# A change to a kernel

A Trainium2 kernel in raw Bass. Each change is traced through the code before it is run; then its result is given, and at the end why.

## The inputs

The reference program's inputs, by name, type and shape:

~~~text
x: float32 [1, 2048, 256]
ctx_768: float32 [1, 1601, 192]
g_xattn: float32 [1]
g_ffn: float32 [1]
L0_xattn_Wq: float32 [256, 256]
L0_xattn_bq: float32 [256]
L0_xattn_Wk: float32 [192, 256]
L0_xattn_bk: float32 [256]
L0_xattn_Wv: float32 [192, 256]
L0_xattn_bv: float32 [256]
L0_xattn_Wo: float32 [256, 256]
L0_xattn_bo: float32 [256]
L0_ffn_router_W: float32 [2, 256, 6]
L0_ffn_router_b: float32 [2, 6]
L0_ffn_gate_bias: float32 [2, 6]
L0_ffn_exp_Wup: float32 [6, 256, 256]
L0_ffn_exp_bup: float32 [6, 256]
L0_ffn_exp_Wg: float32 [6, 256, 256]
L0_ffn_exp_bg: float32 [6, 256]
L0_ffn_exp_Wdown: float32 [6, 256, 256]
L0_ffn_exp_bdown: float32 [6, 256]
L0_ffn_share_Wup: float32 [256, 512]
L0_ffn_share_bup: float32 [512]
L0_ffn_share_Wg: float32 [256, 256]
L0_ffn_share_bg: float32 [256]
L0_ffn_share_Wdown: float32 [256, 256]
L0_ffn_share_bdown: float32 [256]
L0_ffn_norm_w: float32 [2, 256]
~~~

## The kernel

This version passes the check below. Parts that the changes do not touch are left out, as marked.

~~~python
from contextlib import ExitStack
import numpy as np
import concourse.bass as bass
from concourse import mybir
F32 = mybir.dt.float32
F32R = mybir.dt.float32r
ALU = mybir.AluOpType
ACT = mybir.ActivationFunctionType
AX = mybir.AxisListType
P = 128
D = 256
C = D // P
NTOK = 2048
TILES = NTOK // P
GROUP = 512
NG = NTOK // GROUP
TG = GROUP // P
DC = 192
HC = DC // 2
KEYS = 1601
KPAD = KEYS + 1
KB = (KEYS + P - 1) // P
KROWS = [min(P, KEYS - b * P) for b in range(KB)]
SB = [(0, 512), (512, 1024), (1024, 1536), (1536, KPAD)]
TGRP = [range(0, 4), range(4, 8), range(8, 12), range(12, 13)]
NE = 6
ROUNDS = 2
UNITS = 2 + NE
GROUPS = ROUNDS * NG
SCALE = 1.0 / float(np.sqrt(D // 8))
LN_EPS = 1e-5
RMS_EPS = 1e-6
NW = 22
BQ, BK, BV, BU = 0, 2, 4, 6
BG = BU + 2 * UNITS
BDN = BG + 2 * UNITS
NWC = BDN + 2
NCOL = NWC + 2 * GROUPS
R_BO, R_RB = 0, D
R_GB = R_RB + NE * GROUPS
R_G = R_GB + NE * GROUPS
NROW = R_G + 2
W_HI, W_LO, W_HI2 = 0, 32, 64
def up_index(k):
    return k if k < 2 else 4 + 3 * (k - 2)
def gate_index(k):
    return 2 if k < 2 else 5 + 3 * (k - 2)
def down_index(k):
    return 3 if k < 2 else 6 + 3 * (k - 2)
def wait(eng, sem, value):
    if isinstance(value, int) and value <= 0:
        return
    eng.wait_ge(sem, value)
def build(nc, x, ctxT, w_att, w_ffn, cols, rows, w_router, b_down, out):
    with ExitStack() as ctx:
        base = nc.sbuf_base
        place = [(base + 31) // 32 * 32]
        def at(name, shape, dt, offset):
            return nc.alloc_sbuf_tensor_at(name, shape, dt, offset=offset)
        def sb(name, shape, dt=F32):
            size = 4 * int(np.prod(shape[1:]))
            t = at(name, shape, dt, place[0])
            place[0] += (size + 31) // 32 * 32
            return t
        sems = {}
        def sem(name):
            sems[name] = ctx.enter_context(nc.semaphore(name))
            return sems[name]
        colp = sb("colp", [P, NCOL])
        rowp = sb("rowp", [P, NROW])
        ident = sb("ident", [P, P])
        onesr = sb("onesr", [P, P], F32R)
        pick = sb("pick", [P, NE, P], F32R)
        tanh_g = sb("tanh_g", [P, 2])
        bdn2 = sb("bdn2", [P, 2])
        bd = sb("bd", [P, D], F32R)
        wr_hi = sb("wr_hi", [P, GROUPS, C, NE], F32R)
        wr_lo = sb("wr_lo", [P, GROUPS, C, NE], F32R)
        half = sb("half", [P, 1])
        tri = sb("tri", [P, NE, NE])
        wp = sb("wp", [P, TG, P])
        x2 = sb("x2", [P, TILES, D])
# ... lines 83 to 139 left out
        xs_lo = sb("xs_lo", [P, C, GROUP], F32R)
        h32 = sb("h32", [P, 2, C, GROUP])
        h_hi = sb("h_hi", [P, 2, C, GROUP], F32R)
        h_lo = sb("h_lo", [P, 2, C, GROUP], F32R)
        sg = sb("sg", [P, C, GROUP])
        aa = sb("aa", [P, C, GROUP])
        as0 = sb("as0", [P, C, GROUP])
        a_hi = sb("a_hi", [P, 2, C, GROUP], F32R)
        a_lo = sb("a_lo", [P, 2, C, GROUP], F32R)
        ms = sb("ms", [P, GROUP])
        wT = sb("wT", [P, GROUP], F32R)
        sq = sb("sq", [P, GROUP])
        sq_hi = sb("sq_hi", [P, GROUP], F32R)
        sq_lo = sb("sq_lo", [P, GROUP], F32R)
        assert place[0] <= end_a, (place[0], end_a)
        ps = ctx.enter_context(nc.psum_tensor("ps", [P, 8, 512], F32))
        ld_cols, ld_rows, ld_wa, ld_small = sem("ld_cols"), sem("ld_rows"), sem("ld_wa"), sem("ld_small")
        ld_y = [sem(f"ld_y{b}") for b in range(4)]
        ld_x = [sem(f"ld_x{g}") for g in range(NG)]
        ld_w, out_done = sem("ld_w"), sem("out_done")
        zeroed, const, tg_done, ones_done = sem("zeroed"), sem("const"), sem("tg_done"), sem("ones_done")
# ... lines 161 to 171 left out
        o_mm, o_inv, o_sc, o_x2, o_keep, o_bn, o_ag, o_var, o_rs, o_n = (sem(n) for n in (
            "o_mm", "o_inv", "o_sc", "o_x2", "o_keep", "o_bn", "o_ag", "o_var", "o_rs", "o_n"))
        n_mm, n_act = sem("n_mm"), sem("n_act")
        xs_act, xs_pool = sem("xs_act"), sem("xs_pool")
        u_mm, u_act, u_dve = sem("u_mm"), sem("u_act"), sem("u_dve")
        g_mm, g_act = sem("g_mm"), sem("g_act")
        a_mul, a_fin, a_split_hi, a_split_lo = sem("a_mul"), sem("a_fin"), sem("a_split_hi"), sem("a_split_lo")
        b_mm, d_mm = sem("b_mm"), sem("d_mm")
        r_mm, r_dve, r_tanh, r_chain, r_ready, wT_mm, wT_act = (sem(n) for n in (
            "r_mm", "r_dve", "r_tanh", "r_chain", "r_ready", "wT_mm", "wT_act"))
        y_dve, sq_act, sqh_act, sq_pool, ss_mm, ms_dve, ms_pool, y_norm = (sem(n) for n in (
            "y_dve", "sq_act", "sqh_act", "sq_pool", "ss_mm", "ms_dve", "ms_pool", "y_norm"))
        f_mm, f_dve = sem("f_mm"), sem("f_dve")
        def f(ap):
            return ap.bitcast(F32)
        SCORE = [0, 1, 2, 3]
        TBANK = [4, 5]
        OBANK, XBANK = 6, 7
        HB, GB, YB, BB, RB = [0, 1], [2, 3], [4, 5], 6, 7
        kv_jobs = [(e, b) for e in range(C) for b in range(4)]
        KV = 2 * len(kv_jobs)
# ... lines 193 to 204 left out
        def bank_of(*job):
            return order[job] % 8
        def bank_free(eng, *job):
            before = [u for u in users[order[job] % 8] if u[0] < order[job]]
            if before:
                eng.wait_ge(before[-1][1], before[-1][2])
        block = ctx.enter_context(nc.Block())
        @block.sync
        def _(sp):
            sp.dma_start(wa_raw[:], w_att).then_inc(ld_wa, 16)
            for b, (lo, hi) in enumerate(SB):
                hi = min(hi, KEYS)
                sp.dma_start(y_raw[:, :, lo:hi], ctxT[:, :, lo:hi]).then_inc(ld_y[b], 16)
            sp.dma_start(colp[:], cols).then_inc(ld_cols, 16)
            xt = x.rearrange("(t p) d -> p t d", p=P)
            for g in range(NG):
                sp.dma_start(x2[:, TG * g:TG * g + TG, :], xt[:, TG * g:TG * g + TG, :]).then_inc(ld_x[g], 16)
            sp.dma_start(rowp[:], rows.broadcast_to([P, NROW])).then_inc(ld_rows, 16)
            sp.dma_start(wr_raw[:], w_router).then_inc(ld_small, 16)
            sp.wait_ge(zeroed, 1)
            for p0 in (W_HI, W_LO, W_HI2):
                sp.dma_start(bd_raw[p0:p0 + NE, :], b_down).then_inc(ld_small, 16)
            sp.dma_start(stage[:], w_ffn[:, 0, :]).then_inc(ld_w, 16)
            with sp.Fori(1, NW) as m:
                sp.wait_ge(w_done, m)
                sp.dma_start(stage[:], w_ffn[:, bass.ds(m, 1), :].rearrange("p a n -> p (a n)")).then_inc(ld_w, 16)
            ot = out.rearrange("(t p) d -> p t d", p=P)
            for g in range(NG):
                sp.wait_ge(f_dve, TG * (g + 1))
                sp.dma_start(ot[:, TG * g:TG * g + TG, :], x2[:, TG * g:TG * g + TG, :]).then_inc(out_done, 16)
            sp.wait_ge(out_done, 16 * NG)
        @block.gpsimd
        def _(pool):
# ... lines 238 to 259 left out
            wr = "p u c e -> p (u c e)"
            nc.gpsimd.tensor_copy(wr_hi[:].rearrange(wr), wr_raw[:]).then_inc(wh_done, 1)
            nc.gpsimd.tensor_copy(bd_hi[:], bd_raw[:]).then_inc(wh_done, 1)
            pool.wait_ge(wh_done, 4)
            nc.gpsimd.tensor_tensor(wr_lo[:].rearrange(wr), wr_raw[:], f(wr_hi[:]).rearrange(wr), ALU.subtract).then_inc(const, 1)
            nc.gpsimd.tensor_copy(bd[0:W_HI2, :], f(bd_hi[0:W_HI2, :])).then_inc(const, 1)
            pool.wait_ge(const, 5)
            nc.gpsimd.tensor_tensor(bd[W_HI2:P, :], bd_raw[W_HI2:P, :], f(bd_hi[W_HI2:P, :]), ALU.subtract).then_inc(const, 1)
            pool.wait_ge(const, 6)
            pool.wait_ge(vo_mm, KB)
            def attention_rstd(t):
                pool.wait_ge(o_var, t + 1)
                nc.gpsimd.tensor_tensor(rstd[:, bass.ds(t, 1)], var[:, bass.ds(t, 1)], half[:], ALU.pow).then_inc(o_rs, 1)
            def split_weight(m):
                pool.wait_ge(ld_w, 16 * (m + 1))
                nc.gpsimd.tensor_copy(w_hi[:, bass.ds(m, 1), :].rearrange("p a n -> p (a n)"), stage[:]).then_inc(wh_done, 1)
                pool.wait_ge(wh_done, m + 5)
                nc.gpsimd.tensor_tensor(w_lo[:, bass.ds(m, 1), :].rearrange("p a n -> p (a n)"), stage[:],
                                        f(w_hi[:, bass.ds(m, 1), :]).rearrange("p a n -> p (a n)"),
                                        ALU.subtract).then_inc(w_done, 1)
            for m in range(NW - TILES):
                split_weight(m)
# ... lines 282 to 284 left out
            def split_input(u):
                lo = (u % NG) * GROUP
                pool.wait_ge(xs_act, u + 1)
                nc.gpsimd.tensor_tensor(xs_lo[:], state[:, :, bass.ds(lo, GROUP)], f(xs_hi[:]),
                                        ALU.subtract).then_inc(xs_pool, 1)
            def norm(u):
                for c in range(C):
                    pool.wait_ge(sqh_act, C * u + c + 1)
                    nc.gpsimd.tensor_tensor(sq_lo[:], sq[:], f(sq_hi[:]), ALU.subtract).then_inc(sq_pool, 1)
                pool.wait_ge(ms_dve, u + 1)
                nc.gpsimd.tensor_tensor(ms[:], ms[:], half[:].broadcast_to([P, GROUP]), ALU.pow).then_inc(ms_pool, 1)
            split_input(0)
            split_input(1)
            with pool.Fori(1, GROUPS - 1) as u:
                norm(u - 1)
                split_input(u + 1)
            norm(GROUPS - 2)
            norm(GROUPS - 1)
        @block.scalar
        def _(act):
            act.wait_ge(ld_wa, 16)
            for m in (0, 1):
                nc.scalar.copy(wa_hi[0:HC, m, :], wa_raw[0:HC, m, :]).then_inc(wa_split_hi, 1)
            act.wait_ge(zeroed, 2)
            for b, (lo, hi) in enumerate(SB):
                act.wait_ge(ld_y[b], 16)
                nc.scalar.copy(y_hi[:, :, lo:hi], y_raw[:, :, lo:hi]).then_inc(y_split_hi, 1)
            act.wait_ge(ld_rows, 16)
            nc.scalar.activation(tanh_g[:], rowp[:, R_G:R_G + 2], ACT.Tanh).then_inc(tg_done, 1)
            act.wait_ge(ld_cols, 16)
            nc.scalar.activation(bdn2[:], colp[:, BDN:BDN + 2], ACT.Copy, scale=2.0).then_inc(tg_done, 1)
            for which, dst, bias in ((0, k_hi, BK), (1, vT_hi, BV)):
                for j, (e, b) in enumerate(kv_jobs):
# ... lines 318 to 320 left out
                    nc.scalar.activation(dst[:, e, lo:hi], ps[:, bank_of("kv", j), 0:hi - lo], ACT.Identity,
                                         bias=colp[:, bias + e:bias + e + 1]).then_inc(kv_act, 1)
            for g in range(NG):
                for c in range(C):
                    act.wait_ge(lnT_mm, C * g + c + 1)
                    nc.scalar.copy(ln_hi[:, c, :], ps[:, bank_of("T", g, c), :]).then_inc(lnT_act, 1)
                for e in range(C):
                    act.wait_ge(q_mm, C * g + e + 1)
                    nc.scalar.activation(state[:, e, GROUP * g:GROUP * g + GROUP], ps[:, bank_of("Q", g, e), :],
                                         ACT.Identity, bias=colp[:, BQ + e:BQ + e + 1]).then_inc(q_act, 1)
            def exponent(t):
                act.wait_ge(s_neg, t + 1)
                wait(act, t_mm, 4 * t)
                nc.scalar.activation(prob[:, 0:KEYS], ps[:, 0:4, :].rearrange("p b n -> p (b n)")[:, 0:KEYS], ACT.Exp,
                                     bias=negm[:, 0:1], scale=SCALE,
                                     accum_out=rsum[:, bass.ds(t, 1)]).then_inc(s_exp, 1)
            def high_halves(t):
                for i, grp in enumerate(TGRP):
                    act.wait_ge(t_mm, 4 * t + i + 1)
                    n, k0 = len(grp) * P, grp[0] * P
                    rows = KROWS[grp[0]]
                    nc.scalar.copy(pT_hi[0:rows, k0:k0 + n], ps[0:rows, TBANK[i % 2], 0:n]).then_inc(t_act, 1)
            def to_state(t):
                act.wait_ge(n_mm, t + 1)
                nc.scalar.copy(state[:, :, bass.ds(t * P, P)],
                               ps[:, XBANK, 0:D].rearrange("p (c n) -> p c n", c=C)).then_inc(n_act, 1)
            act.wait_ge(vo_mm, KB)
            act.wait_ge(vo_lo, KB)
# ... lines 349 to 352 left out
            with act.Fori(1, TILES - 1) as t:
                high_halves(t)
                to_state(t - 1)
                exponent(t + 1)
            high_halves(TILES - 1)
            to_state(TILES - 2)
            to_state(TILES - 1)
            def input_high(u):
                wait(act, u_mm, 2 * UNITS * u)
                wait(act, y_norm, C * (u - 1))
                nc.scalar.copy(xs_hi[:], state[:, :, bass.ds((u % NG) * GROUP, GROUP)]).then_inc(xs_act, 1)
            def after_up(u, k):
                for c in range(C):
                    n = 2 * UNITS * u + 2 * k + c
                    act.wait_ge(u_mm, n + 1)
                    wait(act, a_mul, n + 1 - 4)
                    wait(act, g_mm, 2 * UNITS * u + 2 * (k - 2) + 2)
                    bias = colp[:, BU + 2 * k + c:BU + 2 * k + c + 1]
                    nc.scalar.activation(h32[:, k % 2, c, :], ps[:, HB[c], :], ACT.Identity, bias=bias).then_inc(u_act, 1)
                    nc.scalar.activation(h_hi[:, k % 2, c, :], ps[:, HB[c], :], ACT.Identity, bias=bias).then_inc(u_act, 1)
            def after_gate(u, k):
                for c in range(C):
                    n = 2 * UNITS * u + 2 * k + c
                    act.wait_ge(g_mm, n + 1)
                    wait(act, a_mul, n + 1 - 2)
                    nc.scalar.activation(sg[:, c, :], ps[:, GB[c], :], ACT.Silu,
                                         bias=colp[:, BG + 2 * k + c:BG + 2 * k + c + 1]).then_inc(g_act, 1)
            def square(u, c):
                act.wait_ge(y_dve, C * u + c + 1)
                wait(act, ss_mm, C * u + c)
                nc.scalar.activation(sq[:], state[:, c, bass.ds((u % NG) * GROUP, GROUP)], ACT.Square).then_inc(sq_act, 1)
                act.wait_ge(sq_act, C * u + c + 1)
                nc.scalar.copy(sq_hi[:], sq[:]).then_inc(sqh_act, 1)
            def group(u, first=False, last=False):
                for k in range(UNITS):
                    if k < UNITS - 1:
                        after_up(u, k + 1)
                    elif not last:
                        after_up(u + 1, 0)
                    after_gate(u, k)
                    if k == 0:
                        act.wait_ge(r_tanh, 2 * u + 1)
                        nc.scalar.activation(rt_w[:], rt_w[:], ACT.Tanh, scale=0.5).then_inc(r_tanh, 1)
                    if k == 1:
                        act.wait_ge(wT_mm, u + 1)
                        wait(act, d_mm, 7 * u)
                        nc.scalar.copy(wT[:], ps[:, RB, :]).then_inc(wT_act, 1)
                    if k in (1, 2) and not first:
                        square(u - 1, k - 1)
                    if k == UNITS - 2 and not last:
                        input_high(u + 1)
            act.wait_ge(o_mm, TILES)
            act.wait_ge(n_mm, TILES)
            act.wait_ge(w_done, NW)
            input_high(0)
            after_up(0, 0)
            group(0, first=True)
            with act.Fori(1, GROUPS - 1) as u:
                group(u)
            group(GROUPS - 1, last=True)
            for c in range(C):
                square(GROUPS - 1, c)
        @block.vector
        def _(dve):
            dve.wait_ge(const, 3)
            dve.wait_ge(zeroed, 5)
            nc.vector.tensor_scalar(onesr[:], wp[:, 0, :], 1.0, None, ALU.add).then_inc(ones_done, 1)
            for e in range(NE):
                nc.vector.tensor_scalar(pick[:, e, :], wp[:, 0, :], ident[:, W_HI + e:W_HI + e + 1],
                                        ident[:, W_LO + e:W_LO + e + 1], ALU.add, ALU.add).then_inc(ones_done, 1)
            for m in (0, 1):
                dve.wait_ge(wa_split_hi, m + 1)
                nc.vector.tensor_tensor(wa_lo[0:HC, m, :], wa_raw[0:HC, m, :], f(wa_hi[0:HC, m, :]),
                                        ALU.subtract).then_inc(wa_split_lo, 1)
            for b, (lo, hi) in enumerate(SB):
                dve.wait_ge(y_split_hi, b + 1)
                nc.vector.tensor_tensor(y_lo[:, :, lo:hi], y_raw[:, :, lo:hi], f(y_hi[:, :, lo:hi]),
                                        ALU.subtract).then_inc(y_split_lo, 1)
            def stats(g):
                dve.wait_ge(ld_x[g], 16)
                for t in range(TG * g, TG * g + TG):
                    nc.vector.bn_stats(bn6[:, t, :], x2[:, t, :]).then_inc(ln_st, 1)
                dve.wait_ge(ln_st, TG * (g + 1))
                for t in range(TG * g, TG * g + TG):
                    nc.vector.bn_aggr(mv[:, t, :], bn6[:, t, :]).then_inc(ln_ag, 1)
                dve.wait_ge(ln_ag, TG * (g + 1))
                nc.vector.tensor_scalar(var[:, TG * g:TG * g + TG], mv[:, TG * g:TG * g + TG, 1], LN_EPS, None,
                                        ALU.add).then_inc(ln_var, 1)
            def kv_low(which, dst, src_hi, bias):
                for j, (e, b) in enumerate(kv_jobs):
                    j += which * len(kv_jobs)
                    lo, hi = SB[b]
                    dve.wait_ge(kv_act, j + 1)
                    nc.vector.scalar_tensor_tensor(out=dst[:, e, lo:hi], in0=ps[:, bank_of("kv", j), 0:hi - lo],
                                                   scalar=colp[:, bias + e:bias + e + 1], in1=f(src_hi[:, e, lo:hi]),
                                                   op0=ALU.add, op1=ALU.subtract).then_inc(kv_dve, 1)
            dve.wait_ge(ld_cols, 16)
            kv_low(0, k_lo, k_hi, BK)
# ... lines 451 to 467 left out
            for b in range(KB):
# ... lines 469 to 471 left out
                nc.vector.tensor_tensor(vo[0:r, b % 2, :], ps[0:r, bank_of("V", b), 0:D], rowp[0:r, R_BO:R_BO + D],
                                        ALU.add).then_inc(vo_add, 1)
                dve.wait_ge(vo_add, b + 1)
                nc.vector.tensor_copy(v_hi[0:r, b, :], vo[0:r, b % 2, :]).then_inc(vo_hi, 1)
                dve.wait_ge(vo_hi, b + 1)
                nc.vector.tensor_tensor(v_lo[0:r, b, :], vo[0:r, b % 2, :], f(v_hi[0:r, b, :]),
                                        ALU.subtract).then_inc(vo_lo, 1)
            def split_q(t):
                wait(dve, s_mm, 4 * t)
                nc.vector.tensor_copy(q_hi[:], state[:, :, bass.ds(t * P, P)]).then_inc(qs_hi, 1)
                dve.wait_ge(qs_hi, t + 1)
                nc.vector.tensor_tensor(q_lo[:], state[:, :, bass.ds(t * P, P)], f(q_hi[:]),
                                        ALU.subtract).then_inc(qs_lo, 1)
            def bank_max(t, b):
                lo, hi = SB[b]
                dve.wait_ge(s_mm, 4 * t + b + 1)
                nc.vector.tensor_reduce(bmax[:, b:b + 1], ps[:, SCORE[b], 0:min(hi, KEYS) - lo], AX.X,
                                        ALU.max).then_inc(s_max, 1)
            def neg_max(t):
                dve.wait_ge(s_max, 4 * t + 4)
                nc.vector.tensor_reduce(bmax[:, 0:1], bmax[:, 0:4], AX.X, ALU.max).then_inc(s_max4, 1)
                dve.wait_ge(s_max4, t + 1)
                nc.vector.tensor_scalar(negm[:], bmax[:, 0:1], -SCALE, None, ALU.mult).then_inc(s_neg, 1)
            def low_half(t, i):
                grp = TGRP[i]
                n, k0, rows = len(grp) * P, grp[0] * P, KROWS[grp[0]]
                dve.wait_ge(t_act, 4 * t + i + 1)
                nc.vector.tensor_tensor(pT_lo[0:rows, k0:k0 + n], ps[0:rows, TBANK[i % 2], 0:n],
                                        f(pT_hi[0:rows, k0:k0 + n]), ALU.subtract).then_inc(t_dve, 1)
            def residual(t):
                one = bass.ds(t, 1)
                dve.wait_ge(s_exp, t + 1)
                nc.vector.reciprocal(rinv[:, one], rsum[:, one]).then_inc(o_inv, 1)
                dve.wait_ge(o_inv, t + 1)
                nc.vector.tensor_tensor(rinv[:, one], rinv[:, one], tanh_g[:, 0:1], ALU.mult).then_inc(o_sc, 1)
                dve.wait_ge(o_sc, t + 1)
                dve.wait_ge(o_mm, t + 1)
                wait(dve, n_mm, t)
                row = x2[:, one, :].rearrange("p a n -> p (a n)")
                nc.vector.scalar_tensor_tensor(out=o_row[:], in0=ps[:, OBANK, 0:D], scalar=rinv[:, one], in1=row,
                                               op0=ALU.mult, op1=ALU.add).then_inc(o_x2, 1)
                dve.wait_ge(o_x2, t + 1)
                nc.vector.bn_stats(bn6[:, 0, :], o_row[:]).then_inc(o_bn, 1)
                dve.wait_ge(o_bn, t + 1)
                nc.vector.tensor_scalar(row, o_row[:], 1.0, None, ALU.mult).then_inc(o_keep, 1)
                nc.vector.bn_aggr(mv[:, 0, :], bn6[:, 0, :]).then_inc(o_ag, 1)
                dve.wait_ge(o_ag, t + 1)
                nc.vector.tensor_scalar(var[:, one], mv[:, 0, 1:2], LN_EPS, None, ALU.add).then_inc(o_var, 1)
            def normed(t):
                one = bass.ds(t, 1)
                dve.wait_ge(o_rs, t + 1)
                nc.vector.tensor_scalar(o_row[:], o_row[:], mv[:, 0, 0:1],
                                        rstd[:, one], ALU.subtract, ALU.mult).then_inc(o_n, 1)
            dve.wait_ge(tg_done, 2)
            dve.wait_ge(q_act, C * NG)
# ... lines 527 to 530 left out
            split_q(1)
            def attention_tile(t, first=False, last=False):
                low_half(t, 0)
                if not first:
                    residual(t - 1)
                low_half(t, 1)
                if not last:
                    bank_max(t + 1, 0)
                low_half(t, 2)
                if not first:
                    normed(t - 1)
                low_half(t, 3)
                if not last:
                    for b in range(1, 4):
                        bank_max(t + 1, b)
                    neg_max(t + 1)
# ... lines 547 to 555 left out
            def h_low(u, k):
                for c in range(C):
                    n = 2 * UNITS * u + 2 * k + c
                    dve.wait_ge(u_act, 2 * n + 2)
                    nc.vector.tensor_tensor(h_lo[:, k % 2, c, :], h32[:, k % 2, c, :], f(h_hi[:, k % 2, c, :]),
                                            ALU.subtract).then_inc(u_dve, 1)
            def activated(u, k):
                for c in range(C):
                    n = 2 * UNITS * u + 2 * k + c
                    m = 2 * (UNITS - 1) * u + 2 * (k - 1) + c
                    dve.wait_ge(g_act, n + 1)
                    if k == 0:
                        nc.vector.tensor_tensor(as0[:, c, :], sg[:, c, :], h32[:, 0, c, :], ALU.mult).then_inc(a_mul, 1)
                        continue
                    nc.vector.tensor_tensor(aa[:, c, :], sg[:, c, :], h32[:, k % 2, c, :], ALU.mult).then_inc(a_mul, 1)
                    dve.wait_ge(a_mul, n + 1)
                    if k == 1:
                        nc.vector.tensor_tensor(aa[:, c, :], aa[:, c, :], as0[:, c, :], ALU.add).then_inc(a_fin, 1)
                    else:
                        dve.wait_ge(b_mm, NE * u + k - 1)
                        nc.vector.tensor_tensor(aa[:, c, :], ps[:, BB, :], aa[:, c, :], ALU.mult).then_inc(a_fin, 1)
                    dve.wait_ge(a_fin, m + 1)
                    wait(dve, d_mm, (UNITS - 1) * u + (k - 2 if k > 2 else 0))
                    nc.vector.tensor_copy(a_hi[:, k % 2, c, :], aa[:, c, :]).then_inc(a_split_hi, 1)
                    dve.wait_ge(a_split_hi, m + 1)
                    nc.vector.tensor_tensor(a_lo[:, k % 2, c, :], aa[:, c, :], f(a_hi[:, k % 2, c, :]),
                                            ALU.subtract).then_inc(a_split_lo, 1)
            CHAIN = 12
            def route_a(u):
                step = [0]
                def link(instruction):
                    step[0] += 1
                    instruction.then_inc(r_chain, 1)
                    dve.wait_ge(r_chain, CHAIN * u + step[0])
                def per_tile(row):
                    return rowp[:, bass.ds(row + u * NE, NE)].unsqueeze(1).broadcast_to([P, TG, NE])
                dve.wait_ge(r_mm, u + 1)
                link(nc.vector.tensor_tensor(rt_g[:], ps[:, RB, 0:TG * P].rearrange("p (t n) -> p t n", t=TG)[:, :, 0:NE],
                                             per_tile(R_RB), ALU.add))
                link(nc.vector.tensor_tensor(rt_b[:], rt_g[:], per_tile(R_GB), ALU.add))
                mine = rt_b[:].unsqueeze(3).broadcast_to([P, TG, NE, NE])
                other = rt_b[:].unsqueeze(2).broadcast_to([P, TG, NE, NE])
                nc.vector.tensor_tensor(rt_gt[:], other, mine, ALU.is_gt).then_inc(r_dve, 1)
                link(nc.vector.tensor_tensor(rt_eq[:], other, mine, ALU.is_equal))
                link(nc.vector.tensor_tensor(rt_eq[:], rt_eq[:], tri[:].unsqueeze(1).broadcast_to([P, TG, NE, NE]), ALU.mult))
                dve.wait_ge(r_dve, 2 * u + 1)
                link(nc.vector.tensor_tensor(rt_gt[:], rt_gt[:], rt_eq[:], ALU.add))
                link(nc.vector.tensor_reduce(rt_c[:], rt_gt[:], AX.X, ALU.add))
                link(nc.vector.tensor_scalar(rt_c[:], rt_c[:], 2.0, None, ALU.is_lt))
                link(nc.vector.tensor_tensor(rt_w[:], rt_g[:], rt_c[:], ALU.mult))
                link(nc.vector.tensor_reduce(rt_s[:], rt_w[:], AX.X, ALU.add))
                link(nc.vector.tensor_scalar(rt_w[:], rt_g[:], 2.0, None, ALU.mult))
                nc.vector.tensor_tensor(rt_w[:], rt_w[:], rt_s[:].unsqueeze(2).broadcast_to([P, TG, NE]),
                                        ALU.subtract).then_inc(r_tanh, 1)
            def route_b(u):
                dve.wait_ge(r_tanh, 2 * u + 2)
                nc.vector.tensor_scalar(rt_w[:], rt_w[:], 0.5, 0.5, ALU.mult, ALU.add).then_inc(r_chain, 1)
                dve.wait_ge(r_chain, CHAIN * u + CHAIN - 1)
                nc.vector.tensor_tensor(rt_w[:], rt_w[:], rt_c[:], ALU.mult).then_inc(r_chain, 1)
                dve.wait_ge(r_chain, CHAIN * u + CHAIN)
                wait(dve, wT_mm, u)
                nc.vector.tensor_copy(rt_h[:], rt_w[:]).then_inc(r_dve, 1)
                dve.wait_ge(r_dve, 2 * u + 2)
                nc.vector.tensor_copy(wp[:, :, W_HI:W_HI + NE], f(rt_h[:])).then_inc(r_ready, 1)
                nc.vector.tensor_copy(wp[:, :, W_HI2:W_HI2 + NE], f(rt_h[:])).then_inc(r_ready, 1)
                nc.vector.tensor_tensor(wp[:, :, W_LO:W_LO + NE], rt_w[:], f(rt_h[:]), ALU.subtract).then_inc(r_ready, 1)
            def group_columns(u):
                return bass.ds((u % NG) * GROUP, GROUP)
            def y_out(u):
                dve.wait_ge(d_mm, (UNITS - 1) * (u + 1))
                for c in range(C):
                    s = state[:, c, group_columns(u)]
                    nc.vector.scalar_tensor_tensor(out=s, in0=ps[:, YB[c], :], scalar=bdn2[:, c:c + 1], in1=s,
                                                   op0=ALU.add, op1=ALU.add).then_inc(y_dve, 1)
            def mean_square(u):
                dve.wait_ge(ss_mm, C * u + C)
                wait(dve, y_norm, C * u)
                nc.vector.tensor_scalar(ms[:], ps[:, RB, :], 1.0 / D, RMS_EPS, ALU.mult, ALU.add).then_inc(ms_dve, 1)
            def rms(u):
                dve.wait_ge(ms_pool, u + 1)
                for c in range(C):
                    s = state[:, c, group_columns(u)]
                    nc.vector.scalar_tensor_tensor(out=s, in0=s, scalar=colp[:, bass.ds(NWC + c + u * C, 1)], in1=ms[:],
                                                   op0=ALU.mult, op1=ALU.mult).then_inc(y_norm, 1)
            def group(u, first=False, last=False):
                for k in range(UNITS):
                    if k == 0:
                        route_a(u)
                    if k < UNITS - 1:
                        h_low(u, k + 1)
                    elif not last:
                        h_low(u + 1, 0)
                    if k == 4 and not first:
                        mean_square(u - 1)
                    if k == 5 and not first:
                        rms(u - 1)
                    activated(u, k)
                    if k == 0:
                        route_b(u)
                        if not first:
                            y_out(u - 1)
            dve.wait_ge(o_mm, TILES)
            dve.wait_ge(w_done, NW)
            dve.wait_ge(n_mm, TILES)
            h_low(0, 0)
            group(0, first=True)
            with dve.Fori(1, GROUPS - 1) as u:
                group(u)
            group(GROUPS - 1, last=True)
            y_out(GROUPS - 1)
            mean_square(GROUPS - 1)
            rms(GROUPS - 1)
            for t in range(TILES):
                dve.wait_ge(f_mm, t + 1)
                nc.vector.scalar_tensor_tensor(out=x2[:, t, :], in0=ps[:, t % 8, 0:D], scalar=tanh_g[:, 1:2],
                                               in1=x2[:, t, :], op0=ALU.mult, op1=ALU.add).then_inc(f_dve, 1)
        @block.tensor
        def _(pe):
            def product(dst, terms):
                last = None
                n = 3 * len(terms)
                i = 0
                for wh, wl, xh, xl in terms:
                    for w, v in ((wh, xh), (wh, xl), (wl, xh)):
                        last = nc.tensor.matmul(dst, w, v, start=(i == 0), stop=(i == n - 1))
                        i += 1
                return last
            def wa(m, c, e, rows=P):
                return (wa_hi[0:rows, m, c * D + e * P:c * D + e * P + P], wa_lo[0:rows, m, c * D + e * P:c * D + e * P + P])
# ... lines 685 to 717 left out
            def scores(t, b):
                lo, hi = SB[b]
                if b == 0:
                    pe.wait_ge(qs_lo, t + 1)
                    wait(pe, s_exp, t)
                product(ps[:, SCORE[b], 0:hi - lo],
                        [(q_hi[:, c, :], q_lo[:, c, :], k_hi[:, c, lo:hi], k_lo[:, c, lo:hi]) for c in range(C)]).then_inc(s_mm, 1)
            def transposes(t, i):
                if i == 0:
                    pe.wait_ge(s_exp, t + 1)
                wait(pe, t_dve, 4 * t + i - 1)
                for n, kb in enumerate(TGRP[i]):
                    r = KROWS[kb]
                    m = nc.tensor.transpose(ps[0:r, TBANK[i % 2], n * P:n * P + P], prob[:, kb * P:kb * P + r], ident[:])
                m.then_inc(t_mm, 1)
            def values(t):
                wait(pe, o_x2, t)
                for i, grp in enumerate(TGRP):
                    pe.wait_ge(t_dve, 4 * t + i + 1)
                    for kb in grp:
                        r = KROWS[kb]
                        ph, pl = pT_hi[0:r, kb * P:kb * P + P], pT_lo[0:r, kb * P:kb * P + P]
                        for n, (p, v) in enumerate(((ph, v_hi), (ph, v_lo), (pl, v_hi))):
                            m = nc.tensor.matmul(ps[:, OBANK, 0:D], p, v[0:r, kb, :], start=(kb == 0 and n == 0),
                                                 stop=(kb == KB - 1 and n == 2))
                m.then_inc(o_mm, 1)
            def normed_transposes(t):
                pe.wait_ge(o_n, t + 1)
                wait(pe, n_act, t)
                for c in range(C):
                    m = nc.tensor.transpose(ps[:, XBANK, c * P:c * P + P], o_row[:, c * P:c * P + P], ident[:])
                m.then_inc(n_mm, 1)
            def attention_tile(t, first=False, last=False):
                transposes(t, 0)
                transposes(t, 1)
                if not last:
                    scores(t + 1, 0)
                transposes(t, 2)
                if not last:
                    scores(t + 1, 1)
                transposes(t, 3)
                if not last:
                    scores(t + 1, 2)
                if not first:
                    normed_transposes(t - 1)
                if not last:
                    scores(t + 1, 3)
                values(t)
            pe.wait_ge(vo_lo, KB)
            for b in range(4):
                scores(0, b)
            attention_tile(0, first=True)
            with pe.Fori(1, TILES - 1) as t:
                attention_tile(t)
            attention_tile(TILES - 1, last=True)
            normed_transposes(TILES - 1)
            def w(m, c, e):
                return w_hi[:, m, c * D + e * P:c * D + e * P + P], w_lo[:, m, c * D + e * P:c * D + e * P + P]
            def up(u, k):
                if k == 0:
                    pe.wait_ge(xs_pool, u + 1)
                for e in range(C):
                    n = 2 * UNITS * u + 2 * k + e
                    wait(pe, u_act, 2 * (n - 1))
                    product(ps[:, HB[e], :], [w(up_index(k), c, e) + (xs_hi[:, c, :], xs_lo[:, c, :])
                                              for c in range(C)]).then_inc(u_mm, 1)
            def gate(u, k):
                pe.wait_ge(u_dve, 2 * UNITS * u + 2 * k + 2)
                for e in range(C):
                    n = 2 * UNITS * u + 2 * k + e
                    wait(pe, g_act, n - 1)
                    product(ps[:, GB[e], :], [w(gate_index(k), c, e) + (h_hi[:, k % 2, c, :], h_lo[:, k % 2, c, :])
                                              for c in range(C)]).then_inc(g_mm, 1)
            def down(u, k):
                pe.wait_ge(a_split_lo, 2 * (UNITS - 1) * u + 2 * k)
                if k == 1:
                    wait(pe, y_dve, C * u)
                for e in range(C):
                    i = 0
                    for c in range(C):
                        wh, wl = w(down_index(k), c, e)
                        ah, al = a_hi[:, k % 2, c, :], a_lo[:, k % 2, c, :]
                        for ww, a in ((wh, ah), (wh, al), (wl, ah)):
                            m = nc.tensor.matmul(ps[:, YB[e], :], ww, a, start=(k == 1 and i == 0),
                                                 stop=(k == UNITS - 1 and i == 5))
                            i += 1
                m.then_inc(d_mm, 1)
            def down_biases(u):
                pe.wait_ge(wT_act, u + 1)
                for e in range(C):
                    nc.tensor.matmul(ps[:, YB[e], :], bd[:, e * P:e * P + P], wT[:], start=False, stop=False)
            def expert_weights(u, k):
                pe.wait_ge(wT_act, u + 1)
                wait(pe, a_fin, 2 * (UNITS - 1) * u + 2 * (k - 1))
                nc.tensor.matmul(ps[:, BB, :], pick[:, k - 2, :], wT[:], start=True, stop=True).then_inc(b_mm, 1)
            def router_weights(u):
                pe.wait_ge(r_ready, 3 * u + 3)
                for i in range(TG):
                    m = nc.tensor.transpose(ps[:, RB, i * P:i * P + P], wp[:, i, :], ident[:])
                m.then_inc(wT_mm, 1)
            def squares(u, c):
                pe.wait_ge(sq_pool, C * u + c + 1)
                nc.tensor.matmul(ps[:, RB, :], onesr[:], sq_hi[:], start=(c == 0), stop=False)
                nc.tensor.matmul(ps[:, RB, :], onesr[:], sq_lo[:], start=False, stop=(c == C - 1)).then_inc(ss_mm, 1)
            def group(u, first=False, last=False):
                for k in range(UNITS):
                    if k < UNITS - 1:
                        up(u, k + 1)
                    elif not last:
                        up(u + 1, 0)
                        router_gates(u + 1)
                    gate(u, k)
                    if k >= 2:
                        expert_weights(u, k)
                        down(u, k - 1)
                    if k == 0 and not first:
                        down(u - 1, UNITS - 1)
                    if k == 1:
                        router_weights(u)
                    if k == 2:
                        down_biases(u)
                        if not first:
                            squares(u - 1, 0)
                    if k == 3 and not first:
                        squares(u - 1, 1)
            def router_gates(u):
                wait(pe, ms_dve, u - 1)
                for i in range(TG):
                    n = 0
                    for c in range(C):
                        xh, xl = xs_hi[:, c, i * P:i * P + P], xs_lo[:, c, i * P:i * P + P]
                        rh = wr_hi[:, bass.ds(u, 1), c, :].rearrange("p a e -> p (a e)")
                        rl = wr_lo[:, bass.ds(u, 1), c, :].rearrange("p a e -> p (a e)")
                        for a, b in ((xh, rh), (xh, rl), (xl, rh)):
                            m = nc.tensor.matmul(ps[:, RB, i * P:i * P + NE], a, b, start=(n == 0), stop=(n == 5))
                            n += 1
                m.then_inc(r_mm, 1)
            pe.wait_ge(w_done, NW)
            pe.wait_ge(n_act, TILES)
            up(0, 0)
            router_gates(0)
            pe.wait_ge(ones_done, 1 + NE)
            group(0, first=True)
            with pe.Fori(1, GROUPS - 1) as u:
                group(u)
            group(GROUPS - 1, last=True)
            down(GROUPS - 1, UNITS - 1)
            for c in range(C):
                squares(GROUPS - 1, c)
            pe.wait_ge(ms_dve, GROUPS)
            for t in range(TILES):
                g = t // TG
                pe.wait_ge(y_norm, C * (NG + g + 1))
                wait(pe, f_dve, t - 7)
                for c in range(C):
                    m = nc.tensor.transpose(ps[:, t % 8, c * P:c * P + P], state[:, c, t * P:t * P + P], ident[:])
                m.then_inc(f_mm, 1)
def kernel(**inputs):
    import concourse.bacc as bacc
    from concourse.bass_utils import run_bass_kernel_spmd as run
    a = {k: np.asarray(v) for k, v in inputs.items()}
    def rows_by_partition(w, p):
        k = w.shape[0] // p
        return w.reshape(k, p, w.shape[1]).transpose(1, 0, 2).reshape(p, k * w.shape[1])
    def columns(v):
        return v.reshape(-1, C, P).transpose(2, 0, 1).reshape(P, -1)
# ... lines 884 to 905 left out
    args = [nc.dram_tensor(k, v.shape, mybir.dt.from_np(v.dtype), kind="ExternalInput").ap() for k, v in arrays.items()]
    o = nc.dram_tensor("out", (NTOK, D), F32, kind="ExternalOutput").ap()
# ... lines 908 to 911 left out
~~~

## The check

Each version is built for the chip and then run in the instruction-level simulator with its race detector on. The run must end, and the outputs must be finite and agree with the reference within bounds. A version can fail by a data race, a semaphore race, a deadlock, NaN or inf, wrong values, a read of memory that it has not written, or a refusal by the build. The simulator fills memory that was never written with NaN and refuses most reads of bytes that still belong to an earlier tile. The race detector takes semaphore waits and drains, with what follows from them, as order. Queue order serves between TensorE's matmuls and transposes, except in the row-tile case below; on another engine it does not order a compute instruction's write after an earlier compute instruction's read, whatever the distance. It also counts as data races, when nothing orders them, two engines on one PSUM bank and 32-partition quadrant, reads included; two matmuls from different row tiles of one tiling mode into one bank and quadrant; and two Pool instructions in which different Q7 cores both read or both write the same 16 partitions, the cores being counted from each operand's start partition. A wait on an engine's compute instruction covers its earlier compute instructions. Most reads of SBUF or PSUM bytes last written under another tensor's name are refused, padding included.

## Change 1, to the kernel above

~~~diff
--- before.py
+++ after.py
@@ -41,6 +41,7 @@
 R_G = R_GB + NE * GROUPS
 NROW = R_G + 2
 W_HI, W_LO, W_HI2 = 0, 32, 64
+R_HI = 96
 def up_index(k):
     return k if k < 2 else 4 + 3 * (k - 2)
 def gate_index(k):
@@ -69,8 +70,8 @@
         colp = sb("colp", [P, NCOL])
         rowp = sb("rowp", [P, NROW])
         ident = sb("ident", [P, P])
-        onesr = sb("onesr", [P, P], F32R)
-        pick = sb("pick", [P, NE, P], F32R)
+        pick = sb("pick", [P, NE + 1, P], F32R)
+        ones2 = sb("ones2", [P, 2], F32R)
         tanh_g = sb("tanh_g", [P, 2])
         bdn2 = sb("bdn2", [P, 2])
         bd = sb("bd", [P, D], F32R)
@@ -146,7 +147,10 @@
         as0 = sb("as0", [P, C, GROUP])
         a_hi = sb("a_hi", [P, 2, C, GROUP], F32R)
         a_lo = sb("a_lo", [P, 2, C, GROUP], F32R)
-        ms = sb("ms", [P, GROUP])
+        msum = sb("msum", [P, TG])
+        root = sb("root", [P, TG])
+        root_h = sb("root_h", [P, TG], F32R)
+        rT = sb("rT", [P, GROUP], F32R)
         wT = sb("wT", [P, GROUP], F32R)
         sq = sb("sq", [P, GROUP])
         sq_hi = sb("sq_hi", [P, GROUP], F32R)
@@ -179,8 +183,9 @@
         b_mm, d_mm = sem("b_mm"), sem("d_mm")
         r_mm, r_dve, r_tanh, r_chain, r_ready, wT_mm, wT_act = (sem(n) for n in (
             "r_mm", "r_dve", "r_tanh", "r_chain", "r_ready", "wT_mm", "wT_act"))
-        y_dve, sq_act, sqh_act, sq_pool, ss_mm, ms_dve, ms_pool, y_norm = (sem(n) for n in (
-            "y_dve", "sq_act", "sqh_act", "sq_pool", "ss_mm", "ms_dve", "ms_pool", "y_norm"))
+        y_dve, sq_act, sqh_act, sq_pool, ss_mm, ms_dve, ms_pool, y_norm, ms_sum, rh_dve, rr_dve, rT_mm, rT_act, rb_mm = (sem(n) for n in (
+            "y_dve", "sq_act", "sqh_act", "sq_pool", "ss_mm", "ms_dve", "ms_pool", "y_norm", "ms_sum", "rh_dve", "rr_dve", "rT_mm",
+            "rT_act", "rb_mm"))
         f_mm, f_dve = sem("f_mm"), sem("f_dve")
         def f(ap):
             return ap.bitcast(F32)
@@ -292,7 +297,7 @@
                     pool.wait_ge(sqh_act, C * u + c + 1)
                     nc.gpsimd.tensor_tensor(sq_lo[:], sq[:], f(sq_hi[:]), ALU.subtract).then_inc(sq_pool, 1)
                 pool.wait_ge(ms_dve, u + 1)
-                nc.gpsimd.tensor_tensor(ms[:], ms[:], half[:].broadcast_to([P, GROUP]), ALU.pow).then_inc(ms_pool, 1)
+                nc.gpsimd.tensor_tensor(root[:], msum[:], half[:].broadcast_to([P, TG]), ALU.pow).then_inc(ms_pool, 1)
             split_input(0)
             split_input(1)
             with pool.Fori(1, GROUPS - 1) as u:
@@ -359,7 +364,7 @@
             to_state(TILES - 1)
             def input_high(u):
                 wait(act, u_mm, 2 * UNITS * u)
-                wait(act, y_norm, C * (u - 1))
+                wait(act, d_mm, (UNITS - 1) * (u - 1))
                 nc.scalar.copy(xs_hi[:], state[:, :, bass.ds((u % NG) * GROUP, GROUP)]).then_inc(xs_act, 1)
             def after_up(u, k):
                 for c in range(C):
@@ -379,10 +384,14 @@
                                          bias=colp[:, BG + 2 * k + c:BG + 2 * k + c + 1]).then_inc(g_act, 1)
             def square(u, c):
                 act.wait_ge(y_dve, C * u + c + 1)
-                wait(act, ss_mm, C * u + c)
+                if c:
+                    act.wait_ge(ss_mm, C * u + c)
                 nc.scalar.activation(sq[:], state[:, c, bass.ds((u % NG) * GROUP, GROUP)], ACT.Square).then_inc(sq_act, 1)
                 act.wait_ge(sq_act, C * u + c + 1)
                 nc.scalar.copy(sq_hi[:], sq[:]).then_inc(sqh_act, 1)
+            def root_transposed(u):
+                act.wait_ge(rT_mm, u + 1)
+                nc.scalar.copy(rT[:], ps[:, RB, :]).then_inc(rT_act, 1)
             def group(u, first=False, last=False):
                 for k in range(UNITS):
                     if k < UNITS - 1:
@@ -399,6 +408,8 @@
                         nc.scalar.copy(wT[:], ps[:, RB, :]).then_inc(wT_act, 1)
                     if k in (1, 2) and not first:
                         square(u - 1, k - 1)
+                    if k == 6 and not first:
+                        root_transposed(u - 1)
                     if k == UNITS - 2 and not last:
                         input_high(u + 1)
             act.wait_ge(o_mm, TILES)
@@ -412,11 +423,14 @@
             group(GROUPS - 1, last=True)
             for c in range(C):
                 square(GROUPS - 1, c)
+            root_transposed(GROUPS - 1)
         @block.vector
         def _(dve):
             dve.wait_ge(const, 3)
             dve.wait_ge(zeroed, 5)
-            nc.vector.tensor_scalar(onesr[:], wp[:, 0, :], 1.0, None, ALU.add).then_inc(ones_done, 1)
+            nc.vector.tensor_scalar(ones2[:], wp[:, 0, 0:2], 1.0, None, ALU.add).then_inc(ones_done, 1)
+            nc.vector.tensor_scalar(pick[:, NE, :], wp[:, 0, :], ident[:, R_HI:R_HI + 1], ident[:, R_HI + 1:R_HI + 2],
+                                    ALU.add, ALU.add).then_inc(ones_done, 1)
             for e in range(NE):
                 nc.vector.tensor_scalar(pick[:, e, :], wp[:, 0, :], ident[:, W_HI + e:W_HI + e + 1],
                                         ident[:, W_LO + e:W_LO + e + 1], ALU.add, ALU.add).then_inc(ones_done, 1)
@@ -506,7 +520,6 @@
                 nc.vector.tensor_tensor(rinv[:, one], rinv[:, one], tanh_g[:, 0:1], ALU.mult).then_inc(o_sc, 1)
                 dve.wait_ge(o_sc, t + 1)
                 dve.wait_ge(o_mm, t + 1)
-                wait(dve, n_mm, t)
                 row = x2[:, one, :].rearrange("p a n -> p (a n)")
                 nc.vector.scalar_tensor_tensor(out=o_row[:], in0=ps[:, OBANK, 0:D], scalar=rinv[:, one], in1=row,
                                                op0=ALU.mult, op1=ALU.add).then_inc(o_x2, 1)
@@ -613,7 +626,7 @@
                 dve.wait_ge(r_chain, CHAIN * u + CHAIN - 1)
                 nc.vector.tensor_tensor(rt_w[:], rt_w[:], rt_c[:], ALU.mult).then_inc(r_chain, 1)
                 dve.wait_ge(r_chain, CHAIN * u + CHAIN)
-                wait(dve, wT_mm, u)
+                wait(dve, rT_mm, u - 1)
                 nc.vector.tensor_copy(rt_h[:], rt_w[:]).then_inc(r_dve, 1)
                 dve.wait_ge(r_dve, 2 * u + 2)
                 nc.vector.tensor_copy(wp[:, :, W_HI:W_HI + NE], f(rt_h[:])).then_inc(r_ready, 1)
@@ -629,18 +642,29 @@
                                                    op0=ALU.add, op1=ALU.add).then_inc(y_dve, 1)
             def mean_square(u):
                 dve.wait_ge(ss_mm, C * u + C)
-                wait(dve, y_norm, C * u)
-                nc.vector.tensor_scalar(ms[:], ps[:, RB, :], 1.0 / D, RMS_EPS, ALU.mult, ALU.add).then_inc(ms_dve, 1)
+                nc.vector.tensor_reduce(msum[:], ps[:, RB, 0:2 * TG * C].rearrange("p (c i n) -> p n i c", c=C, n=2)[:, 0, :, :],
+                                        AX.X, ALU.add).then_inc(ms_sum, 1)
+                dve.wait_ge(ms_sum, u + 1)
+                nc.vector.tensor_scalar(msum[:], msum[:], 1.0 / D, RMS_EPS, ALU.mult, ALU.add).then_inc(ms_dve, 1)
+            def root_halves(u):
+                dve.wait_ge(ms_pool, u + 1)
+                nc.vector.tensor_copy(root_h[:], root[:]).then_inc(rh_dve, 1)
+                dve.wait_ge(rh_dve, u + 1)
+                nc.vector.tensor_copy(wp[:, :, R_HI:R_HI + 1], f(root_h[:]).unsqueeze(2)).then_inc(rr_dve, 1)
+                nc.vector.tensor_tensor(wp[:, :, R_HI + 1:R_HI + 2], root[:].unsqueeze(2), f(root_h[:]).unsqueeze(2),
+                                        ALU.subtract).then_inc(rr_dve, 1)
             def rms(u):
-                dve.wait_ge(ms_pool, u + 1)
+                dve.wait_ge(rb_mm, u + 1)
                 for c in range(C):
                     s = state[:, c, group_columns(u)]
-                    nc.vector.scalar_tensor_tensor(out=s, in0=s, scalar=colp[:, bass.ds(NWC + c + u * C, 1)], in1=ms[:],
-                                                   op0=ALU.mult, op1=ALU.mult).then_inc(y_norm, 1)
+                    nc.vector.scalar_tensor_tensor(out=s, in0=s, scalar=colp[:, bass.ds(NWC + c + u * C, 1)],
+                                                   in1=ps[:, RB, :], op0=ALU.mult, op1=ALU.mult).then_inc(y_norm, 1)
             def group(u, first=False, last=False):
                 for k in range(UNITS):
                     if k == 0:
                         route_a(u)
+                    if k == UNITS - 1 and not first:
+                        rms(u - 1)
                     if k < UNITS - 1:
                         h_low(u, k + 1)
                     elif not last:
@@ -648,7 +672,7 @@
                     if k == 4 and not first:
                         mean_square(u - 1)
                     if k == 5 and not first:
-                        rms(u - 1)
+                        root_halves(u - 1)
                     activated(u, k)
                     if k == 0:
                         route_b(u)
@@ -664,6 +688,7 @@
             group(GROUPS - 1, last=True)
             y_out(GROUPS - 1)
             mean_square(GROUPS - 1)
+            root_halves(GROUPS - 1)
             rms(GROUPS - 1)
             for t in range(TILES):
                 dve.wait_ge(f_mm, t + 1)
@@ -743,7 +768,6 @@
                 m.then_inc(o_mm, 1)
             def normed_transposes(t):
                 pe.wait_ge(o_n, t + 1)
-                wait(pe, n_act, t)
                 for c in range(C):
                     m = nc.tensor.transpose(ps[:, XBANK, c * P:c * P + P], o_row[:, c * P:c * P + P], ident[:])
                 m.then_inc(n_mm, 1)
@@ -817,8 +841,19 @@
                 m.then_inc(wT_mm, 1)
             def squares(u, c):
                 pe.wait_ge(sq_pool, C * u + c + 1)
-                nc.tensor.matmul(ps[:, RB, :], onesr[:], sq_hi[:], start=(c == 0), stop=False)
-                nc.tensor.matmul(ps[:, RB, :], onesr[:], sq_lo[:], start=False, stop=(c == C - 1)).then_inc(ss_mm, 1)
+                for i in range(TG):
+                    col = 2 * (c * TG + i)
+                    nc.tensor.matmul(ps[:, RB, col:col + 2], sq_hi[:, i * P:i * P + P], ones2[:], start=True, stop=False)
+                    m = nc.tensor.matmul(ps[:, RB, col:col + 2], sq_lo[:, i * P:i * P + P], ones2[:], start=False, stop=True)
+                m.then_inc(ss_mm, 1)
+            def root_transposes(u):
+                pe.wait_ge(rr_dve, 2 * u + 2)
+                for i in range(TG):
+                    m = nc.tensor.transpose(ps[:, RB, i * P:i * P + P], wp[:, i, :], ident[:])
+                m.then_inc(rT_mm, 1)
+            def root_broadcast(u):
+                pe.wait_ge(rT_act, u + 1)
+                nc.tensor.matmul(ps[:, RB, :], pick[:, NE, :], rT[:], start=True, stop=True).then_inc(rb_mm, 1)
             def group(u, first=False, last=False):
                 for k in range(UNITS):
                     if k < UNITS - 1:
@@ -840,8 +875,12 @@
                             squares(u - 1, 0)
                     if k == 3 and not first:
                         squares(u - 1, 1)
+                    if k == 5 and not first:
+                        root_transposes(u - 1)
+                    if k == 6 and not first:
+                        root_broadcast(u - 1)
             def router_gates(u):
-                wait(pe, ms_dve, u - 1)
+                wait(pe, y_norm, C * (u - 1))
                 for i in range(TG):
                     n = 0
                     for c in range(C):
@@ -856,7 +895,7 @@
             pe.wait_ge(n_act, TILES)
             up(0, 0)
             router_gates(0)
-            pe.wait_ge(ones_done, 1 + NE)
+            pe.wait_ge(ones_done, 2 + NE)
             group(0, first=True)
             with pe.Fori(1, GROUPS - 1) as u:
                 group(u)
@@ -864,7 +903,9 @@
             down(GROUPS - 1, UNITS - 1)
             for c in range(C):
                 squares(GROUPS - 1, c)
-            pe.wait_ge(ms_dve, GROUPS)
+            root_transposes(GROUPS - 1)
+            root_broadcast(GROUPS - 1)
+            pe.wait_ge(y_norm, C * GROUPS)
             for t in range(TILES):
                 g = t // TG
                 pe.wait_ge(y_norm, C * (NG + g + 1))
~~~

### Trace

1. Hunks in order.
 - Constant `R_HI = 96`. `onesr` and `ms` go. `pick` gains slot NE. New tensors are `ones2`, `msum`, `root`, `root_h`, `rT`.
 - New semaphores: `ms_sum, rh_dve, rr_dve, rT_mm, rT_act, rb_mm`.
 - Pool `norm`: pow over [P, 4], from `msum` into `root`.
 - ACT `input_high`: the `y_norm` wait becomes a `d_mm` wait.
 - ACT `square`: no `ss_mm` wait for c=0. `root_transposed` is added at k=6 and at the end.
 - DVE setup: `ones2` and `pick[:, NE, :]`.
 - DVE `residual`: `wait(dve, n_mm, t)` removed. `route_b`: waits `rT_mm` u-1.
 - DVE `mean_square`, `root_halves` and `rms` rewritten. `rms` moves to k=7 and reads bank 7 (RB).
 - PE `normed_transposes`: `wait(pe, n_act, t)` removed.
 - PE `squares` per tile; `root_transposes` at k=5, `root_broadcast` at k=6; `router_gates` waits `y_norm`; `ones_done` 2+NE; the tail waits `y_norm` 16.

2. Setup. `ones2` and `pick[:, NE, :]` add 1.0 or the ident columns 96 and 97 to the zeroed `wp[:, 0, :]`. The DVE posts 1+1+6 = 8 increments, and PE waits `2 + NE` = 8. Space falls: 512 B of `onesr` and 2048 B of `ms` leave, while 512 B of `pick`, 2048 B of `rT` and small tensors arrive.

3. `input_high`. Does round 2 still read normalised state? `input_high(4)` needs `rms(0)`. It waits d_mm >= 21, which `down(2,7)` posts in PE group(3), k=0. Before it PE ran `router_gates(3)`, which waits y_norm >= 4, so `rms(0)` and `rms(1)` are done. In general d_mm 7(u-1) carries y_norm 2(u-2), and 2(u-3) is needed. The reads of xs_hi stay covered by u_mm >= 16u, since `router_gates(u-1)` precedes `up(u-1,1)` on PE.

4. `square(u,0)` without `ss_mm`. It overwrites sq and sq_hi, last read by Pool and by `squares(u-1,1)`. It waits y_dve 2u+1. `y_out(u)` on DVE follows `mean_square(u-1)`, which waited ss_mm 2u, so the PE reads are over; Pool's are too, through the sq_pool wait in front of those matmuls. For c=1 the wait is kept.

5. `residual(t)` without n_mm t. It rewrites `o_row`, which `normed_transposes(t-1)` reads. It still has `dve.wait_ge(o_mm, t + 1)`. In PE `attention_tile(t)`, `normed_transposes(t - 1)` stands before `values(t)`, whose last matmul posts o_mm t+1. For t=15, o_mm 16 comes after `normed_transposes(14)` likewise. The removed wait was implied.

6. `normed_transposes(t)` without n_act t. It writes bank 7 (`XBANK`), columns 0 to 255, which `to_state(t-1)` on ACT reads. What orders that read before the write? What remains is `pe.wait_ge(o_n, t + 1)`.
 - t=1: `normed(1)` runs in DVE tile 2 after `low_half(2,2)`, which waits t_act 11. ACT posts t_act 9 to 12 in `high_halves(2)`, after `to_state(0)` in its trip t=1. Ordered.
 - t=8: `normed(8)` follows t_act 39, which is in `high_halves(9)`, after `to_state(7)` in trip 8. Ordered.
 - t=14: `normed(14)` in DVE tile 15 follows t_act 63, in `high_halves(15)`; `to_state(13)` was in trip 14. Ordered.
 - t=15: ACT ends with `high_halves(TILES - 1)`, `to_state(TILES - 2)`, `to_state(TILES - 1)`. So `to_state(14)` comes after the last t_act increment, 64. Can o_n 16 imply it?

7. Following o_n 16 backwards: `normed(15)` waits o_rs 16; Pool's pow waits o_var 16; that is `residual(15)`, which waits s_exp 16 and o_mm 16.
 - s_exp 16 is `exponent(15)`, in ACT trip 14. It comes after `to_state(13)` and before `to_state(14)`.
 - o_mm 16 is `values(15)`, which waits t_dve 64, hence t_act 64, hence `high_halves(15)`. That still precedes `to_state(14)`.
 - n_mm 15 lets `to_state(14)` start, but its finish posts only n_act 15, and no printed line consumes that before the write. The next n_act wait, `pe.wait_ge(n_act, TILES)`, stands after the transposes.

 So ACT's read of `ps[:, XBANK, 0:D]` in `to_state(14)` and PE's write in `normed_transposes(15)` are unordered. The removed line at t=15 was n_act >= 15, exactly that edge. Time would normally separate them, but the detector takes waits, not time. The PSUM page of the Trainium skill also names TensorE writing and ScalarE reading one bank and quadrant as a collision pair. The DVE tail (lines 547 to 555), the ACT start (349 to 352) and the Pool lines 282 to 284 are left out; nothing printed suggests an n_act wait there.

8. RB chain of the second phase, group(u), for cycles. `squares` (PE k=2,3) leads to `mean_square` (DVE k=4), Pool pow, `root_halves` (DVE k=5), `root_transposes` (PE end of k=5), ACT copy (k=6), `root_broadcast` (PE k=6), `rms` (DVE start of k=7), `router_gates(u+1)` (PE k=7). PE's k=6 matmuls need `h_low` and `activated(5)`, which DVE reaches without `rms`. ACT's `input_high(u+1)` stands after `root_transposed`, and `up(u+1,0)` comes later on PE. No cycle appears.

9. Bank 7 in that phase. `router_weights` writes after r_ready, `squares` after wT_act, `root_transposes` after rr_dve, `root_broadcast` after rT_act, `router_gates(u+1)` after y_norm 2u, each following the previous reader. `wp` columns 96 and 97 are written after ss_mm 2u, which is behind `router_weights(u)`. From u=2 on, `route_b(u)` waits rT_mm u-1, behind both earlier readers of wp.

10. Values and legality. Each two-column pair in `squares` is opened and closed before the next start, so clearing the bank's bits, as the PSUM page describes, costs no finished data. The reduce takes n=0 and sums over c. wT now carries rows 96 and 97, but the `pick` slots for experts are zero there; `bd` depends on the unprinted zeroing of `bd_raw`. `rms` has one tensor input in PSUM. Pool's operands `msum`, `root` and `half` lie in SBUF.

11. Weighing. The certain item on the printed code is step 7, the bank 7 overlap at the last attention tile, met before the second phase. It does not depend on the schedule, because no chain of waits exists. The other places closed. The forecast is a data race, with a small allowance for an unseen wait in the omitted tail.

Verdict before the run: it fails with a data race (chance of passing: 10 in 100).

### Result

The version failed with a data race.

~~~text
PsumBankConflict: PSUM bank conflict (core 0): PE WRITE(ps) and the earlier Activation READ(ps) both use PSUM bank 7, partitions 0-31, and nothing orders them: the earlier instruction is Activation instruction #135 and engine PE is only synchronized with Activation instructions through #134.
Prior Instruction I-474 : ACT TensorCopy wait:S[n_mm]>=15 out=[dt.float32@state_63_set+1792:[[4096, 128], [2048, 2], [1, 128]]] in=[dt.float32@ps_set+3584:[[4096, 128], [1, 256]]]  update:S[n_act]++1
Current Instruction I-3001 :  PE Matmult wait:S[o_n]>=16 out=[dt.float32@ps_set+3584:[[4096, 128], [1, 128]]] in=[dt.float32@ident_51_set:[[128, 128], [1, 128]], dt.float32@o_row_90_set:[[256, 128], [1, 128]]] start_tensor_calc=True stop_tensor_calc=True is_transpose=True tile_size=(128, 128) tile_position=(0, 0) 
~~~

## Trying a fix

Step 7 found this: I-474 is `to_state(14)` reading bank 7 after n_mm 15, I-3001 is `normed_transposes(15)` writing it after only o_n 16. The removed n_act wait set it off. PE needs n_act 15 before the last call; step 6 covers the earlier ones.

~~~diff
--- before.py
+++ after.py
@@ -795,4 +795,5 @@
                 attention_tile(t)
             attention_tile(TILES - 1, last=True)
+            pe.wait_ge(n_act, TILES - 1)
             normed_transposes(TILES - 1)
             def w(m, c, e):
~~~

n_act 15 is posted by the completion of `to_state(14)`, so its read now precedes the write. `to_state(14)` needs n_mm 15, which PE posts before this wait, so no cycle arises. The increment to 16 follows n_mm 16, hence the wait. Tiles 1 to 14 stay ordered through t_act. The remaining risk is a fault in the rewritten RMS phase that this race hid; its waits and counts close on the printed lines. Chance of passing: 88 in 100.

The patched version passed the check.

The passing run confirms that the n_act wait before the last `normed_transposes` closes the race, and that no second fault stood behind it in the check; the patched version was not run on a chip. The patch cures the fault. It gives back the removed wait for the last tile alone. The line could also return inside `normed_transposes`, at the price of waits that the loop's t_act chain already implies.

## Why change 1 failed

The deciding rule is the check's: two engines on one PSUM bank and quadrant need an order. Before the change, `wait(pe, n_act, t)` gave it directly on every tile from 1 on. The write also falls on the very columns that `to_state` reads, so the order is needed for the data as well as for the bank. The PSUM page of the Trainium skill names a TensorE write against a ScalarE read as a collision. No run on a chip shows whether the overlap would be met there: `values(15)`, `residual(15)`, the Pool pow and `normed(15)` stand before the write, but none of them waits for the read.

The trace in hindsight. Steps 6 and 7 decided it, and they hold: t=1, 8 and 14 close through t_act, and t=15 does not. The DVE tail, lines 547 to 555, was left out and step 7 said so; the message confirms that no wait there supplied the edge. Step 2's "Space falls" is right only of free space: 2560 B leave and, with the four small tensors padded to 32 B each, 2688 B arrive, so the tensors together take 128 B more per partition. Step 10 left the zeroing of `bd_raw` open. The patched version still contains the rewritten RB chain, the `square` and `input_high` waits and the `residual` removal, so the check found no fault in what steps 2 to 5 and 8 to 10 cover.

To carry over. When a wait is removed as implied by a longer chain, test the last trip after the loop separately: the peeled tail may issue the protected read after the last increment that the chain covers, as `to_state(TILES - 2)` follows `high_halves(TILES - 1)` here.
